# A change to a kernel

A Trainium2 kernel in raw Bass. Each change is traced through the code before it is run; then its result is given, and at the end why.

## The inputs

From the reference program:

~~~python
kernel_name = 'mk_cond_resid_d2_seqx_r8_14b6c7'
~~~

The reference program's inputs, by name, type and shape:

~~~text
x: float32 [64, 32, 512]
itok_B_6_15: int32 [64]
itok_B_3_7: int32 [64]
L0_cond_base_weight: float32 [512, 512]
L0_cond_base_bias: float32 [512]
L0_cond_lora_A_w: float32 [32, 16, 512]
L0_cond_lora_B_w: float32 [32, 512, 16]
L1_cond_A: float32 [8, 512, 16]
L1_cond_B: float32 [8, 16, 512]
~~~

## The kernel

This version passes the check below.

~~~python
from contextlib import ExitStack
import concourse.bass as bass
from concourse import mybir
F32 = mybir.dt.float32
F32R = mybir.dt.float32r
I32 = mybir.dt.int32
U32 = mybir.dt.uint32
ALU = mybir.AluOpType
ACT = mybir.ActivationFunctionType
P = 128
B, S, D = 64, 32, 512
R = 16
N0, N1 = 32, 8
C = D // P
NB = P // S
NBLK = B * S // P
PAIRS = NBLK // 2
WARM_UPS = 8
L0, L1 = 0, 1
HI, LO = 0, 1
GROUPS = (N0 + N1) * R // P
G_COL, BB_COL = D, D + P
ROW = BB_COL + 4
def two_lora_layers(nc, x, ids0, ids1, weight, bias, lora_a, lora_b, l1_a, l1_b, out):
    x_blocks = x.rearrange("(k a) s d -> k (a s) d", a=NB)
    out_blocks = out.rearrange("(k a) s d -> k (a s) d", a=NB)
    ctx = ExitStack()
    with ctx:
        def sb(name, shape, dtype=F32):
            return ctx.enter_context(nc.sbuf_tensor(name, shape, dtype))
        def sem(name):
            return ctx.enter_context(nc.semaphore(name))
        ids = sb("ids", [1, NBLK, 2, NB], I32)
        w_rows = sb("w_rows", [P, C, D])
        a_rows = sb("a_rows", [P, C, D])
        bw_rows = sb("bw_rows", [P, P, R])
        a1_rows = sb("a1_rows", [N1 * C, P, R])
        b1_rows = sb("b1_rows", [P, D])
        bias_all = sb("bias_all", [P, D])
        x_in = sb("x_in", [P, 2, D])
        ident = sb("ident", [P, P])
        batch_mask = sb("batch_mask", [P, NB, S])
        wd = sb("wd", [P, 2, C, P + D + P], F32R)
        table0_rounded = sb("table0_rounded", [P, N0, 2, C, R], F32R)
        table1_rounded = sb("table1_rounded", [P, N1, 2, C, R], F32R)
        bw_cols = sb("bw_cols", [P, C, N0 * R])
        a1_cols = sb("a1_cols", [P, C, N1 * R])
        b1_cols = sb("b1_cols", [P, C, P])
        c1_sum = sb("c1_sum", [P, C, P])
        by_rank_table = sb("by_rank_table", [P, GROUPS, ROW])
        ids_all = sb("ids_all", [P, 2, NBLK, NB], I32)
        ids_all_f = sb("ids_all_f", [P, 2, NBLK, NB])
        rank_mask = sb("rank_mask", [P, 2, NB])
        row_of_rank = sb("row_of_rank", [P, 2, NB], I32)
        row_of_rank_f = sb("row_of_rank_f", [P, 2, NB])
        row_terms = sb("row_terms", [P, NBLK, 2, NB])
        row_sums = sb("row_sums", [P, NBLK])
        rows = sb("rows", [P, NBLK], U32)
        rows_now = [sb("rows_now_even", [P, 1], U32), sb("rows_now_odd", [P, 1], U32)]
        bias_b1_terms = sb("bias_b1_terms", [P, D])
        gathered_rows = sb("gathered_rows", [P, 2, ROW])
        xt = sb("xt", [P, 2, C, 2, P], F32R)
        up_rows = sb("up_rows", [P, 2, 2, D], F32R)
        bb_sel = sb("bb_sel", [P, 2, 1])
        g_sel = sb("g_sel", [P, 2, NB, 2, R])
        u_blocks = sb("u_blocks", [P, P])
        u_own = sb("u_own", [P, P])
        u_sel = sb("u_sel", [P, 2, P], F32R)
        warm = sb("warm", [P, P])
        xb = sb("xb", [P, 2, D])
        y = sb("y", [P, 2, D])
        psum = ctx.enter_context(nc.psum_tensor("psum", [P, 8, D], F32))
        banks = [psum[:, i, :] for i in range(8)]
        U, EDGE_U, XT = 4, 5, 7
        HALF = D // 2
        W_LEFT, D_AT, U_AT = (0, P), (P + D, 0), ((1, HALF), (0, 0))
        def products(slot):
            return psum[:, 2 * slot:2 * slot + 2, W_LEFT[slot]:W_LEFT[slot] + HALF]
        def u_of(slot):
            at_bank, left = U_AT[slot]
            return psum[:, 2 * slot + at_bank, left:left + P]
        by_rank_dram = nc.dram_tensor("by_rank", (GROUPS * P, ROW), F32, kind="Internal").ap()
        ids_in, a_in, bw_in = sem("ids_in"), sem("a_in"), sem("bw_in")
        w_in = [sem("w_in_first"), sem("w_in_second")]
        a1_in, b1_in, bias_all_in = sem("a1_in"), sem("b1_in"), sem("bias_all_in")
        x_loaded = [sem("x_loaded_even"), sem("x_loaded_odd")]
        y_stored = [sem("y_stored_even"), sem("y_stored_odd")]
        pool_step, zeros_ready = sem("pool_step"), sem("zeros_ready")
        ids_all_in, table_stored = sem("ids_all_in"), sem("table_stored")
        gathered = [sem("gathered_even"), sem("gathered_odd")]
        ident_ready, masks_ready = sem("ident_ready"), sem("masks_ready")
        rows_step, rows_ready, rows_now_ready = sem("rows_step"), sem("rows_ready"), sem("rows_now_ready")
        gather_issued = sem("gather_issued")
        filled = sem("filled")
        act_drained = sem("act_drained")
        dve_drained = sem("dve_drained")
        c1_summed, c1_lo_ready = sem("c1_summed"), sem("c1_lo_ready")
        bias_b1_step, bias_b1_ready = sem("bias_b1_step"), sem("bias_b1_ready")
        xt_filled = sem("xt_filled")
        u_filled = sem("u_filled")
        gh_filled = sem("gh_filled")
        out_filled = sem("out_filled")
        xt_hi_ready, xt_lo_ready = sem("xt_hi_ready"), sem("xt_lo_ready")
        up_ready, g_ready = sem("up_ready"), sem("g_ready")
        up_hi_ready, warm_ready = sem("up_hi_ready"), sem("warm_ready")
        u_blocks_ready, u_own_ready = sem("u_blocks_ready"), sem("u_own_ready")
        u_hi_ready, u_ready = sem("u_hi_ready"), sem("u_ready")
        y_ready, xb_ready = sem("y_ready"), sem("xb_ready")
        sel0_ready, sel1_ready = sem("sel0_ready"), sem("sel1_ready")
        FILL_BANKS = 7
        BW_FILL, A1_FILL, B1_FILL, A1_ROWS_FILL, BW_ROWS_FILL = 0, 4, 5, 6, 7
        G_FILL, W_FILL, A_FILL, C1_FILL, FILLS = 11, 12, 16, 20, 21
        BY_ACT = [f for f in range(FILLS) if f not in (B1_FILL, BW_FILL, BW_FILL + 2, BW_ROWS_FILL, BW_ROWS_FILL + 2, G_FILL)]
        BY_DVE = [f for f in range(FILLS) if f not in (A1_FILL, BW_FILL + 1, BW_FILL + 3, A1_ROWS_FILL,
                                                      BW_ROWS_FILL + 1, BW_ROWS_FILL + 3)]
        def bank(f):
            return banks[f % FILL_BANKS]
        def wait_drained(engine, f):
            engine.wait_ge(act_drained, sum(g <= f for g in BY_ACT))
            engine.wait_ge(dve_drained, sum(g <= f for g in BY_DVE))
        block = ctx.enter_context(nc.Block())
        @block.sync
        def _(sp):
            w_view = weight.rearrange("(c p) d -> p c d", p=P)
            half = D // 2
            sp.dma_start(bw_rows[:, :, :], lora_b.rearrange("n (c p) r -> (n c) p r", p=P)).then_inc(bw_in, 16)
            sp.dma_start(a1_rows[:, :, :], l1_a.rearrange("n (c p) r -> (n c) p r", p=P)).then_inc(a1_in, 16)
            sp.dma_start(b1_rows[:, :], l1_b.rearrange("n r d -> (n r) d")).then_inc(b1_in, 16)
            sp.dma_start(w_rows[:, :, 0:half], w_view[:, :, 0:half]).then_inc(w_in[0], 16)
            sp.dma_start(w_rows[:, :, half:D], w_view[:, :, half:D]).then_inc(w_in[1], 16)
            sp.dma_start(bias_all[:, :], bias.rearrange("(a n) -> a n", a=1).to_broadcast([P, D])).then_inc(bias_all_in, 16)
            for layer, ids_of in ((L0, ids0), (L1, ids1)):
                sp.dma_start(ids_all[:, layer, :, :].rearrange("p k b -> p (k b)"),
                             ids_of.rearrange("(a k) -> a k", a=1).to_broadcast([P, B])).then_inc(ids_all_in, 16)
            sp.dma_start(x_in[:, 0, :], x_blocks[0, :, :]).then_inc(x_loaded[0], 16)
            sp.dma_start(a_rows[:, :, :], lora_a.rearrange("(g n) r d -> (n r) g d", g=C)).then_inc(a_in, 16)
            for layer, ids_of in ((L0, ids0), (L1, ids1)):
                sp.dma_start(ids[0:1, :, layer, :],
                             ids_of.rearrange("(a k b) -> a k b", a=1, b=NB)).then_inc(ids_in, 16)
            sp.dma_start(x_in[:, 1, :], x_blocks[1, :, :]).then_inc(x_loaded[1], 16)
            table_view = by_rank_dram.rearrange("(g p) c -> p g c", p=P)
            def store_table(first, last, left, right):
                sp.dma_start(table_view[:, first:last, left:right],
                             by_rank_table[:, first:last, left:right]).then_inc(table_stored, 16)
            wait_drained(sp, A1_ROWS_FILL)
            store_table(GROUPS - 1, GROUPS, 0, D)
            wait_drained(sp, BW_ROWS_FILL + 1)
            store_table(0, 2, 0, D)
            wait_drained(sp, BW_ROWS_FILL + 3)
            store_table(2, 4, 0, D)
            sp.wait_ge(zeros_ready, 2)
            sp.wait_ge(bias_b1_ready, 1)
            wait_drained(sp, G_FILL)
            store_table(0, GROUPS, D, ROW)
            def load(k, slot):
                sp.wait_ge(xt_filled, k - 1)
                sp.wait_ge(xb_ready, k - 1)
                sp.dma_start(x_in[:, slot, :], x_blocks[k, :, :]).then_inc(x_loaded[slot], 16)
            def store(k, slot):
                sp.wait_ge(y_ready, k + 1)
                sp.dma_start(out_blocks[k, :, :], y[:, slot, :]).then_inc(y_stored[slot], 16)
            load(2, 0)
            with sp.Fori(0, PAIRS - 2) as i:
                load(i * 2 + 3, 1)
                store(i * 2, 0)
                load(i * 2 + 4, 0)
                store(i * 2 + 1, 1)
            load(NBLK - 1, 1)
            for k in range(NBLK - 4, NBLK):
                store(k, k % 2)
            for s in range(2):
                sp.wait_ge(y_stored[s], 16 * (NBLK // 2))
        @block.gpsimd
        def _(pool):
            nc.gpsimd.memset(ident[:, :], 0.0).then_inc(pool_step, 1)
            nc.gpsimd.memset(g_sel[:, :, :, :, :], 0.0).then_inc(pool_step, 1)
            nc.gpsimd.memset(rank_mask[:, :, :], 1.0).then_inc(pool_step, 1)
            nc.gpsimd.memset(batch_mask[:, :, :], 1.0).then_inc(pool_step, 1)
            pool.wait_ge(pool_step, 4)
            nc.gpsimd.affine_select(out=ident[:, :], in_=ident[:, :], compare_op=ALU.not_equal, fill=1.0,
                                    base=0, pattern=[[-1, P]], channel_multiplier=1).then_inc(ident_ready, 1)
            nc.gpsimd.iota(row_of_rank[:, :, :], pattern=[[(N0 - 1) * R, 2], [-2 * R, NB]], base=0,
                           channel_multiplier=1).then_inc(pool_step, 1)
            bands = ((rank_mask[:, :, :], [[-R, 2], [-2 * R, NB]], [[R, 2], [2 * R, NB]], R),
                     (batch_mask[:, :, :], [[-S, NB], [0, S]], [[S, NB], [0, S]], S))
            for band, below, above, height in bands:
                nc.gpsimd.affine_select(out=band, in_=band, compare_op=ALU.is_ge, fill=0.0, base=0,
                                        pattern=below, channel_multiplier=1).then_inc(pool_step, 1)
            pool.wait_ge(pool_step, 7)
            for band, below, above, height in bands:
                nc.gpsimd.affine_select(out=band, in_=band, compare_op=ALU.is_ge, fill=0.0, base=height - 1,
                                        pattern=above, channel_multiplier=-1).then_inc(masks_ready, 1)
            for s in range(2):
                nc.gpsimd.affine_select(out=g_sel[:, s, :, :, :], in_=g_sel[:, s, :, :, :],
                                        compare_op=ALU.not_equal, fill=1.0, base=0, pattern=[[-1, P]],
                                        channel_multiplier=1).then_inc(masks_ready, 1)
            nc.gpsimd.memset(by_rank_table[:, :, BB_COL:ROW], 0.0).then_inc(zeros_ready, 1)
            nc.gpsimd.memset(by_rank_table[:, GROUPS - 1, G_COL:BB_COL], 0.0).then_inc(zeros_ready, 1)
            def gather(k, slot, free=True):
                if free:
                    pool.wait_ge(g_ready, k - 1)
                    pool.wait_ge(up_ready, k - 1)
                nc.gpsimd.tensor_copy(rows_now[slot][:, :], rows[:, bass.ds(k, 1)]).then_inc(rows_now_ready, 1)
                pool.wait_ge(rows_now_ready, k + 1)
                pool.sem_inc(gather_issued, 1)
                nc.gpsimd.indirect_dma_start(out=gathered_rows[:, slot, :], out_offset=None, in_=by_rank_dram[:, :],
                                             in_offset=bass.IndirectOffsetOnAxis(ap=rows_now[slot][:, :], axis=0),
                                             ).then_inc(gathered[slot], 16)
            def up_low(k, slot):
                pool.wait_ge(up_hi_ready, k + 1)
                nc.gpsimd.tensor_tensor(out=up_rows[:, slot, LO, :], in0=gathered_rows[:, slot, 0:D],
                                        in1=up_rows[:, slot, HI, :], op=ALU.subtract).then_inc(up_ready, 1)
            def add_bias(k, pair, slot, free=True):
                pool.wait_ge(x_loaded[slot], pair * 16 + 16)
                if free:
                    pool.wait_ge(y_ready, k - 1)
                nc.gpsimd.tensor_tensor(out=xb[:, slot, :], in0=x_in[:, slot, :], in1=bias_all[:, :],
                                        op=ALU.add).then_inc(xb_ready, 1)
            def step(k, slot, next_pair):
                up_low(k, slot)
                gather(k + 2, slot)
                add_bias(k + 1, next_pair, 1 - slot)
            pool.wait_ge(bias_all_in, 16)
            for s in range(2):
                add_bias(s, 0, s, free=False)
            pool.wait_ge(rows_ready, 1)
            pool.wait_ge(table_stored, 4 * 16)
            gather(0, 0, free=False)
            gather(1, 1, free=False)
            up_low(0, 0)
            gather(2, 0)
            with pool.Fori(0, PAIRS - 2) as i:
                step(i * 2 + 1, 1, i + 1)
                step(i * 2 + 2, 0, i + 1)
            step(NBLK - 3, 1, PAIRS - 1)
            up_low(NBLK - 2, 0)
            add_bias(NBLK - 1, PAIRS - 1, 1)
            up_low(NBLK - 1, 1)
        def adapters_of(engine, k, layer):
            _, values = nc.values_load_multi_w_load_instructions(
                ids[0:1, bass.ds(k, 1), layer, :], engines=[engine.engine], min_val=0,
                max_val=(N0, N1)[layer] - 1,
                skip_runtime_bounds_check_because="the inputs index the adapter tables")
            return values
        @block.tensor
        def _(pe):
            def fill_room(f):
                if f >= FILL_BANKS:
                    wait_drained(pe, f - FILL_BANKS)
            pe.wait_ge(warm_ready, 1)
            for _ in range(WARM_UPS):
                nc.tensor.matmul(banks[XT][:, 0:P], warm[:, :], warm[:, :], start=True, stop=True)
            pe.wait_ge(ident_ready, 1)
            pe.wait_ge(bw_in, 16)
            for q in range(4):
                for r in range(4):
                    last = nc.tensor.transpose(bank(BW_FILL + q)[:, r * P:(r + 1) * P], bw_rows[:, :, 4 * q + r],
                                               ident[:, :])
                last.then_inc(filled, 1)
            pe.wait_ge(a1_in, 16)
            for r in range(R):
                last = nc.tensor.transpose(bank(A1_FILL)[:, r * N1 * C:(r + 1) * N1 * C], a1_rows[:, :, r],
                                           ident[0:N1 * C, 0:N1 * C])
            last.then_inc(filled, 1)
            pe.wait_ge(b1_in, 16)
            for c in range(C):
                last = nc.tensor.transpose(bank(B1_FILL)[:, c * P:(c + 1) * P], b1_rows[:, c * P:(c + 1) * P],
                                           ident[:, :])
            last.then_inc(filled, 1)
            wait_drained(pe, A1_FILL)
            for c in range(C):
                last = nc.tensor.transpose(bank(A1_ROWS_FILL)[:, c * P:(c + 1) * P], a1_cols[:, c, :], ident[:, :])
            last.then_inc(filled, 1)
            for g in range(4):
                fill_room(BW_ROWS_FILL + g)
                for c in range(C):
                    last = nc.tensor.transpose(bank(BW_ROWS_FILL + g)[:, c * P:(c + 1) * P],
                                               bw_cols[:, c, g * P:(g + 1) * P], ident[:, :])
                last.then_inc(filled, 1)
            wait_drained(pe, B1_FILL)
            for g in range(4):
                for oc in range(C):
                    last = nc.tensor.matmul(bank(G_FILL)[:, g * P:(g + 1) * P], bw_cols[:, oc, g * P:(g + 1) * P],
                                            b1_cols[:, oc, :], start=(oc == 0), stop=(oc == C - 1))
            last.then_inc(filled, 1)
            for c in range(C):
                fill_room(W_FILL + c)
                if c % 2 == 0:
                    pe.wait_ge(w_in[c // 2], 16)
                for oc in range(C):
                    last = nc.tensor.transpose(bank(W_FILL + c)[:, oc * P:(oc + 1) * P],
                                               w_rows[:, oc, c * P:(c + 1) * P], ident[:, :])
                last.then_inc(filled, 1)
            def transpose_x(pair, slot):
                pe.wait_ge(x_loaded[slot], pair * 16 + 16)
                for c in range(C):
                    last = nc.tensor.transpose(banks[XT][:, c * P:(c + 1) * P], x_in[:, slot, c * P:(c + 1) * P],
                                               ident[:, :])
                last.then_inc(xt_filled, 1)
            transpose_x(0, 0)
            pe.wait_ge(a_in, 16)
            for g in range(4):
                fill_room(A_FILL + g)
                for c in range(C):
                    last = nc.tensor.transpose(bank(A_FILL + g)[:, c * P:(c + 1) * P],
                                               a_rows[:, g, c * P:(c + 1) * P], ident[:, :])
                last.then_inc(filled, 1)
            fill_room(C1_FILL)
            for c in range(C):
                for oc in range(C):
                    last = nc.tensor.matmul(bank(C1_FILL)[:, c * P:(c + 1) * P], w_rows[:, oc, c * P:(c + 1) * P],
                                            b1_cols[:, oc, :], start=(oc == 0), stop=(oc == C - 1))
            last.then_inc(filled, 1)
            HALVES = ((HI, HI), (HI, LO), (LO, HI))
            def base(k, slot, chunks, with_d=True):
                left = W_LEFT[slot]
                regions = [(left, left + HALF, P), (left, left + HALF, P + HALF)]
                if with_d:
                    at_bank, at = U_AT[slot]
                    start = min(at, left)
                    regions[at_bank] = (start, start + HALF + P, min(D_AT[slot], P + at_bank * HALF))
                for c in chunks:
                    for n, (x_part, w_part) in enumerate(HALVES):
                        for half, (start, end, col) in enumerate(regions):
                            last = nc.tensor.matmul(psum[:, 2 * slot + half, start:end], xt[:, slot, c, x_part, :],
                                                    wd[:, w_part, c, col:col + end - start],
                                                    start=(c == 0 and n == 0), stop=(c == C - 1 and n == 2))
                if with_d and C - 1 in chunks:
                    last.then_inc(u_filled, 1)
            def edge_d(slot):
                for c in range(C):
                    for n, (x_part, d_part) in enumerate(HALVES):
                        last = nc.tensor.matmul(banks[EDGE_U][:, 0:P], xt[:, slot, c, x_part, :],
                                                wd[:, d_part, c, D_AT[slot]:D_AT[slot] + P],
                                                start=(c == 0 and n == 0), stop=(c == C - 1 and n == 2))
                last.then_inc(u_filled, 1)
            def wait_x(k):
                pe.wait_ge(xt_hi_ready, k + 1)
                pe.wait_ge(xt_lo_ready, k + 1)
            def wait_d(k):
                pe.wait_ge(sel0_ready, k + 1)
                pe.wait_ge(sel1_ready, k + 1)
            def add_gh(k, slot):
                pe.wait_ge(u_own_ready, k + 1)
                pe.wait_ge(g_ready, k + 1)
                nc.tensor.matmul(banks[U][:, 0:P], g_sel[:, slot, :, :, :], u_own[:, :],
                                 start=True, stop=True).then_inc(gh_filled, 1)
            def up(k, slot):
                pe.wait_ge(up_ready, k + 1)
                pe.wait_ge(u_ready, k + 1)
                for half in range(2):
                    for u_part, r_part in HALVES:
                        last = nc.tensor.matmul(products(slot)[:, half, :], u_sel[:, u_part, :],
                                                up_rows[:, slot, r_part, half * HALF:(half + 1) * HALF],
                                                start=False, stop=True, skip_group_check=True)
                last.then_inc(out_filled, 1)
            def step(pair, slot, y_free=True):
                k = pair * 2 + slot
                wait_x(k)
                transpose_x(pair + slot, 1 - slot)
                wait_d(k)
                if y_free:
                    pe.wait_ge(y_ready, k - 1)
                base(k, slot, [0])
                add_gh(k - 1, 1 - slot)
                base(k, slot, range(1, C - 1))
                up(k - 1, 1 - slot)
                base(k, slot, [C - 1])
            wait_drained(pe, A_FILL + 1)
            wait_x(0)
            transpose_x(0, 1)
            base(0, 0, range(C), with_d=False)
            wait_d(0)
            edge_d(0)
            pe.wait_ge(masks_ready, 4)
            step(0, 1, y_free=False)
            with pe.Fori(1, PAIRS - 1) as i:
                step(i, 0)
                step(i, 1)
            step(PAIRS - 1, 0)
            wait_x(NBLK - 1)
            wait_d(NBLK - 1)
            pe.wait_ge(y_ready, NBLK - 2)
            edge_d(1)
            add_gh(NBLK - 2, 0)
            base(NBLK - 1, 1, range(0, C // 2), with_d=False)
            up(NBLK - 2, 0)
            add_gh(NBLK - 1, 1)
            base(NBLK - 1, 1, range(C // 2, C), with_d=False)
            up(NBLK - 1, 1)
        def by_adapter(fill, n):
            return bank(fill)[:, :].rearrange("p (c n r) -> p n c r", c=C, n=n)
        def by_rank(fill, n):
            return bank(fill)[:, :].rearrange("p (r n c) -> p c n r", n=n, c=C)
        def ranks_of_bw(q):
            return bw_cols[:, :, :].rearrange("p c (n r) -> p c n r", r=R)[:, :, :, 4 * q:4 * q + 4]
        def selected(slot, b, layer):
            col = D_AT[slot] + (b * 2 + layer) * R
            return wd[:, :, :, col:col + R]
        @block.scalar
        def _(act):
            def copy(dst, src):
                return nc.scalar.activation(dst, src, ACT.Copy)
            for q in (1, 3):
                act.wait_ge(filled, BW_FILL + q + 1)
                copy(ranks_of_bw(q), by_rank(BW_FILL + q, N0)).then_inc(act_drained, 1)
            act.wait_ge(filled, A1_FILL + 1)
            copy(a1_cols[:, :, :].rearrange("p c (n r) -> p c n r", r=R), by_rank(A1_FILL, N1)).then_inc(act_drained, 1)
            act.wait_ge(filled, A1_ROWS_FILL + 1)
            copy(by_rank_table[:, GROUPS - 1, 0:D], bank(A1_ROWS_FILL)[:, :]).then_inc(act_drained, 1)
            for g in (1, 3):
                act.wait_ge(filled, BW_ROWS_FILL + g + 1)
                copy(by_rank_table[:, g, 0:D], bank(BW_ROWS_FILL + g)[:, :]).then_inc(act_drained, 1)
            for c in range(C):
                act.wait_ge(filled, W_FILL + c + 1)
                copy(wd[:, HI, c, P:P + D], bank(W_FILL + c)[:, :]).then_inc(act_drained, 1)
            def xt_high(k, slot, free=True):
                act.wait_ge(xt_filled, k + 1)
                if free:
                    act.wait_ge(u_filled, k - 1)
                copy(xt[:, slot, :, HI, :], banks[XT].rearrange("p (c m) -> p c m", c=C)).then_inc(xt_hi_ready, 1)
            def select(k, slot, free=True):
                if free:
                    act.wait_ge(u_filled, k - 1)
                n0 = adapters_of(act, k, L0)
                for b in range(NB):
                    last = copy(selected(slot, b, L0), table0_rounded[:, bass.ds(n0[b], 1), :, :, :])
                last.then_inc(sel0_ready, 1)
            def up_high(k, slot, pair, free=True):
                act.wait_ge(gathered[slot], pair * 16 + 16)
                if free:
                    act.wait_ge(u_filled, k)
                copy(up_rows[:, slot, HI, :], gathered_rows[:, slot, 0:D]).then_inc(up_hi_ready, 1)
            def u_high(k):
                act.wait_ge(gh_filled, k + 1)
                copy(u_sel[:, HI, :], banks[U][:, 0:P]).then_inc(u_hi_ready, 1)
            def step(k, slot, pair):
                up_high(k, slot, pair)
                xt_high(k + 1, 1 - slot)
                u_high(k - 1)
                select(k + 1, 1 - slot)
            xt_high(0, 0, free=False)
            for g in range(4):
                act.wait_ge(filled, A_FILL + g + 1)
                copy(table0_rounded[:, g * 8:g * 8 + 8, 0, :, :], by_adapter(A_FILL + g, 8)).then_inc(act_drained, 1)
            act.wait_ge(ids_in, 32)
            wait_drained(act, A_FILL + 3)
            for s in range(2):
                select(s, s, free=False)
            act.wait_ge(c1_summed, 1)
            copy(table1_rounded[:, :, 0, :, :],
                 c1_sum[:, :, :].rearrange("p c (n r) -> p n c r", r=R)).then_inc(act_drained, 1)
            xt_high(1, 1, free=False)
            up_high(0, 0, 0, free=False)
            with act.Fori(0, PAIRS - 1) as i:
                step(i * 2 + 1, 1, i)
                step(i * 2 + 2, 0, i + 1)
            up_high(NBLK - 1, 1, PAIRS - 1)
            u_high(NBLK - 2)
            u_high(NBLK - 1)
        @block.vector
        def _(dve):
            nc.vector.memset(warm[:, :], 0.0).then_inc(warm_ready, 1)
            def low(dst, whole, high):
                return nc.vector.tensor_tensor(out=dst, in0=whole, in1=high, op=ALU.subtract)
            for q in (0, 2):
                dve.wait_ge(filled, BW_FILL + q + 1)
                nc.vector.tensor_copy(ranks_of_bw(q), by_rank(BW_FILL + q, N0)).then_inc(dve_drained, 1)
            dve.wait_ge(filled, B1_FILL + 1)
            nc.vector.tensor_copy(b1_cols[:, :, :],
                                  bank(B1_FILL)[:, :].rearrange("p (c m) -> p c m", c=C)).then_inc(dve_drained, 1)
            for g in (0, 2):
                dve.wait_ge(filled, BW_ROWS_FILL + g + 1)
                nc.vector.tensor_copy(by_rank_table[:, g, 0:D], bank(BW_ROWS_FILL + g)[:, :]).then_inc(dve_drained, 1)
            dve.wait_ge(bias_all_in, 16)
            dve.wait_ge(b1_in, 16)
            nc.vector.tensor_tensor(out=bias_b1_terms[:, :], in0=b1_rows[:, :], in1=bias_all[:, :],
                                    op=ALU.mult).then_inc(bias_b1_step, 1)
            dve.wait_ge(bias_b1_step, 1)
            dve.wait_ge(zeros_ready, 2)
            nc.vector.reduce_sum(by_rank_table[:, GROUPS - 1, BB_COL:BB_COL + 1], bias_b1_terms[:, :],
                                 axis=mybir.AxisListType.X).then_inc(bias_b1_ready, 1)
            dve.wait_ge(ids_all_in, 32)
            nc.vector.tensor_copy(ids_all_f[:, :, :, :], ids_all[:, :, :, :]).then_inc(rows_step, 1)
            dve.wait_ge(masks_ready, 2)
            nc.vector.tensor_copy(row_of_rank_f[:, :, :], row_of_rank[:, :, :]).then_inc(rows_step, 1)
            dve.wait_ge(rows_step, 2)
            for layer in (L0, L1):
                nc.vector.scalar_tensor_tensor(
                    out=row_terms[:, :, layer, :], in0=ids_all_f[:, layer, :, :], scalar=float(R),
                    in1=row_of_rank_f[:, layer, :].unsqueeze(1).to_broadcast([P, NBLK, NB]),
                    op0=ALU.mult, op1=ALU.add).then_inc(rows_step, 1)
            dve.wait_ge(rows_step, 4)
            for layer in (L0, L1):
                nc.vector.tensor_tensor(
                    out=row_terms[:, :, layer, :], in0=row_terms[:, :, layer, :],
                    in1=rank_mask[:, layer, :].unsqueeze(1).to_broadcast([P, NBLK, NB]),
                    op=ALU.mult).then_inc(rows_step, 1)
            dve.wait_ge(rows_step, 6)
            nc.vector.reduce_sum(row_sums[:, :], row_terms[:, :, :, :].rearrange("p k t b -> p k (t b)"),
                                 axis=mybir.AxisListType.X).then_inc(rows_step, 1)
            dve.wait_ge(rows_step, 7)
            nc.vector.tensor_copy(rows[:, :], row_sums[:, :]).then_inc(rows_ready, 1)
            dve.wait_ge(filled, G_FILL + 1)
            nc.vector.tensor_copy(by_rank_table[:, 0:4, G_COL:BB_COL],
                                  bank(G_FILL)[:, :].rearrange("p (g m) -> p g m", m=P)).then_inc(dve_drained, 1)
            for c in range(C):
                dve.wait_ge(act_drained, sum(g <= W_FILL + c for g in BY_ACT))
                low(wd[:, LO, c, P:P + D], bank(W_FILL + c)[:, :], wd[:, HI, c, P:P + D]).then_inc(dve_drained, 1)
            def xt_low(k, slot):
                dve.wait_ge(xt_hi_ready, k + 1)
                low(xt[:, slot, :, LO, :], banks[XT].rearrange("p (c m) -> p c m", c=C),
                    xt[:, slot, :, HI, :]).then_inc(xt_lo_ready, 1)
            def select(k, slot, n1, free=True):
                if free:
                    dve.wait_ge(u_filled, k - 1)
                for b in range(NB):
                    last = nc.vector.tensor_copy(selected(slot, b, L1), table1_rounded[:, bass.ds(n1[b], 1), :, :, :])
                last.then_inc(sel1_ready, 1)
            def select_g(slot, n1, pair):
                dve.wait_ge(gathered[slot], pair * 16 + 16)
                nc.vector.tensor_copy(bb_sel[:, slot, :], gathered_rows[:, slot, BB_COL:BB_COL + 1])
                for b in range(NB):
                    ranks = slice(2 * R * b, 2 * R * b + R)
                    last = nc.vector.tensor_copy(g_sel[ranks, slot, b, L1, :],
                                                 gathered_rows[ranks, slot, bass.ds(n1[b] * R + G_COL, R)])
                last.then_inc(g_ready, 1)
            def transpose_u(k, slot, source=None):
                dve.wait_ge(u_filled, k + 1)
                nc.vector.transpose(out=u_blocks[:, :], in_=u_of(slot) if source is None else source).then_inc(u_blocks_ready, 1)
                dve.wait_ge(u_blocks_ready, k + 1)
                dve.wait_ge(g_ready, k + 1)
                nc.vector.scalar_tensor_tensor(out=u_own[:, :], in0=u_blocks[:, :], scalar=bb_sel[:, slot, :],
                                               in1=batch_mask[:, :, :].rearrange("p b s -> p (b s)"),
                                               op0=ALU.add, op1=ALU.mult).then_inc(u_own_ready, 1)
            def u_split(k):
                dve.wait_ge(u_hi_ready, k + 1)
                low(u_sel[:, LO, :], banks[U][:, 0:P], u_sel[:, HI, :]).then_inc(u_ready, 1)
            def finish(k, pair, slot, stored=True):
                dve.wait_ge(out_filled, k + 1)
                dve.wait_ge(xb_ready, k + 1)
                if stored:
                    dve.wait_ge(y_stored[slot], pair * 16)
                nc.vector.tensor_tensor(out=y[:, slot, :].rearrange("p (h n) -> p h n", h=2), in0=products(slot),
                                        in1=xb[:, slot, :].rearrange("p (h n) -> p h n", h=2),
                                        op=ALU.add).then_inc(y_ready, 1)
            def step(k, slot, last_pair, next_pair, stored=True, source=None):
                transpose_u(k - 1, 1 - slot, source)
                xt_low(k + 1, 1 - slot)
                n1 = adapters_of(dve, k + 1, L1)
                u_split(k - 1)
                select(k + 1, 1 - slot, n1)
                select_g(1 - slot, n1, next_pair)
                finish(k - 1, last_pair, 1 - slot, stored)
            xt_low(0, 0)
            for g in range(4):
                dve.wait_ge(act_drained, sum(h <= A_FILL + g for h in BY_ACT))
                low(table0_rounded[:, g * 8:g * 8 + 8, 1, :, :], by_adapter(A_FILL + g, 8),
                    table0_rounded[:, g * 8:g * 8 + 8, 0, :, :]).then_inc(dve_drained, 1)
            dve.wait_ge(dve_drained, sum(g <= B1_FILL for g in BY_DVE))
            dve.wait_ge(filled, C1_FILL + 1)
            nc.vector.tensor_tensor(out=c1_sum[:, :, :], in0=bank(C1_FILL)[:, :].rearrange("p (c m) -> p c m", c=C),
                                    in1=b1_cols[:, :, :], op=ALU.add).then_inc(c1_summed, 1)
            dve.wait_ge(c1_summed, 1)
            dve.wait_ge(act_drained, sum(g <= C1_FILL for g in BY_ACT))
            low(table1_rounded[:, :, 1, :, :], c1_sum[:, :, :].rearrange("p c (n r) -> p n c r", r=R),
                table1_rounded[:, :, 0, :, :]).then_inc(c1_lo_ready, 1)
            dve.wait_ge(c1_lo_ready, 1)
            dve.sem_inc(dve_drained, 1)
            xt_low(1, 1)
            dve.wait_ge(ids_in, 32)
            dve.wait_ge(masks_ready, 4)
            n1_of_first = [adapters_of(dve, s, L1) for s in range(2)]
            for s in range(2):
                select(s, s, n1_of_first[s], free=False)
            for s in range(2):
                select_g(s, n1_of_first[s], 0)
            step(1, 1, 0, 1, stored=False, source=banks[EDGE_U][:, 0:P])
            step(2, 0, 0, 1, stored=False)
            with dve.Fori(1, PAIRS - 1) as i:
                step(i * 2 + 1, 1, i, i + 1)
                step(i * 2 + 2, 0, i, i + 1)
            transpose_u(NBLK - 2, 0)
            u_split(NBLK - 2)
            dve.wait_ge(gh_filled, NBLK - 1)
            transpose_u(NBLK - 1, 1, banks[EDGE_U][:, 0:P])
            finish(NBLK - 2, PAIRS - 1, 0)
            u_split(NBLK - 1)
            finish(NBLK - 1, PAIRS - 1, 1)
_INPUTS = ["x", "itok_B_6_15", "itok_B_3_7", "L0_cond_base_weight", "L0_cond_base_bias",
           "L0_cond_lora_A_w", "L0_cond_lora_B_w", "L1_cond_A", "L1_cond_B"]
def kernel(**inputs):
    import numpy as np
    import concourse.bacc as bacc
    from concourse.bass_utils import run_bass_kernel_spmd
    nc = bacc.Bacc("TRN2", target_bir_lowering=False, num_devices=1)
    arrays, args = {}, []
    for name in _INPUTS:
        a = np.ascontiguousarray(inputs[name])
        arrays[f"in_{name}"] = a
        args.append(nc.dram_tensor(f"in_{name}", a.shape, mybir.dt.from_np(a.dtype), kind="ExternalInput").ap())
    out = nc.dram_tensor("out", (B, S, D), F32, kind="ExternalOutput").ap()
    two_lora_layers(nc, *args, out)
    return run_bass_kernel_spmd(nc, [arrays], core_ids=[0]).results[0]["out"]
~~~

## The check

Each version is built for the chip and then run in the instruction-level simulator with its race detector on. The run must end, and the outputs must be finite and agree with the reference within bounds. A version can fail by a data race, a semaphore race, a deadlock, NaN or inf, wrong values, a read of memory that it has not written, or a refusal by the build. The simulator fills memory that was never written with NaN and refuses most reads of bytes that still belong to an earlier tile.

## Change 1, to the kernel above

~~~diff
--- before.py
+++ after.py
@@ -44,10 +44,11 @@
         table0_rounded = sb("table0_rounded", [P, N0, 2, C, R], F32R)
         table1_rounded = sb("table1_rounded", [P, N1, 2, C, R], F32R)
         bw_cols = sb("bw_cols", [P, C, N0 * R])
-        a1_cols = sb("a1_cols", [P, C, N1 * R])
         b1_cols = sb("b1_cols", [P, C, P])
         c1_sum = sb("c1_sum", [P, C, P])
-        by_rank_table = sb("by_rank_table", [P, GROUPS, ROW])
+        bw_by_rank = sb("bw_by_rank", [P, R, P])
+        a1_by_rank = sb("a1_by_rank", [N1 * C, R, P])
+        row_ends = sb("row_ends", [P, GROUPS, ROW - D])
         ids_all = sb("ids_all", [P, 2, NBLK, NB], I32)
         ids_all_f = sb("ids_all_f", [P, 2, NBLK, NB])
         rank_mask = sb("rank_mask", [P, 2, NB])
@@ -89,6 +90,7 @@
         ids_all_in, table_stored = sem("ids_all_in"), sem("table_stored")
         gathered = [sem("gathered_even"), sem("gathered_odd")]
         ident_ready, masks_ready = sem("ident_ready"), sem("masks_ready")
+        act_by_rank_ready, dve_by_rank_ready = sem("act_by_rank_ready"), sem("dve_by_rank_ready")
         rows_step, rows_ready, rows_now_ready = sem("rows_step"), sem("rows_ready"), sem("rows_now_ready")
         gather_issued = sem("gather_issued")
         filled = sem("filled")
@@ -108,13 +110,11 @@
         y_ready, xb_ready = sem("y_ready"), sem("xb_ready")
         sel0_ready, sel1_ready = sem("sel0_ready"), sem("sel1_ready")
         FILL_BANKS = 7
-        BW_FILL, A1_FILL, B1_FILL, A1_ROWS_FILL, BW_ROWS_FILL = 0, 4, 5, 6, 7
-        G_FILL, W_FILL, A_FILL, C1_FILL, FILLS = 11, 12, 16, 20, 21
-        BY_ACT = [f for f in range(FILLS) if f not in (B1_FILL, BW_FILL, BW_FILL + 2, BW_ROWS_FILL, BW_ROWS_FILL + 2, G_FILL)]
-        BY_DVE = [f for f in range(FILLS) if f not in (A1_FILL, BW_FILL + 1, BW_FILL + 3, A1_ROWS_FILL,
-                                                      BW_ROWS_FILL + 1, BW_ROWS_FILL + 3)]
+        BW_FILL, B1_FILL, G_FILL, W_FILL, A_FILL, C1_FILL, FILLS = 0, 4, 5, 6, 10, 14, 15
+        BY_ACT = [f for f in range(FILLS) if f not in (BW_FILL, BW_FILL + 2, B1_FILL, G_FILL)]
+        BY_DVE = [f for f in range(FILLS) if f not in (BW_FILL + 1, BW_FILL + 3)]
         def bank(f):
-            return banks[f % FILL_BANKS]
+            return banks[(f + EDGE_U - C1_FILL) % FILL_BANKS]
         def wait_drained(engine, f):
             engine.wait_ge(act_drained, sum(g <= f for g in BY_ACT))
             engine.wait_ge(dve_drained, sum(g <= f for g in BY_DVE))
@@ -138,20 +138,17 @@
                 sp.dma_start(ids[0:1, :, layer, :],
                              ids_of.rearrange("(a k b) -> a k b", a=1, b=NB)).then_inc(ids_in, 16)
             sp.dma_start(x_in[:, 1, :], x_blocks[1, :, :]).then_inc(x_loaded[1], 16)
-            table_view = by_rank_dram.rearrange("(g p) c -> p g c", p=P)
-            def store_table(first, last, left, right):
-                sp.dma_start(table_view[:, first:last, left:right],
-                             by_rank_table[:, first:last, left:right]).then_inc(table_stored, 16)
-            wait_drained(sp, A1_ROWS_FILL)
-            store_table(GROUPS - 1, GROUPS, 0, D)
-            wait_drained(sp, BW_ROWS_FILL + 1)
-            store_table(0, 2, 0, D)
-            wait_drained(sp, BW_ROWS_FILL + 3)
-            store_table(2, 4, 0, D)
+            for n, by_rank_part, row in ((N0, bw_by_rank, 0), (N1, a1_by_rank, N0 * R)):
+                done = 1 if n == N0 else 2
+                sp.wait_ge(act_by_rank_ready, done)
+                sp.wait_ge(dve_by_rank_ready, done)
+                for c in range(C):
+                    view = by_rank_dram[row:row + n * R, c * P:(c + 1) * P].rearrange("(n r) o -> n r o", r=R)
+                    sp.dma_start(view, by_rank_part[bass.ds(c, n, step=C), :, :]).then_inc(table_stored, 16)
             sp.wait_ge(zeros_ready, 2)
             sp.wait_ge(bias_b1_ready, 1)
             wait_drained(sp, G_FILL)
-            store_table(0, GROUPS, D, ROW)
+            sp.dma_start(by_rank_dram.rearrange("(g p) c -> p g c", p=P)[:, :, D:ROW], row_ends[:, :, :]).then_inc(table_stored, 16)
             def load(k, slot):
                 sp.wait_ge(xt_filled, k - 1)
                 sp.wait_ge(xb_ready, k - 1)
@@ -194,8 +191,8 @@
                 nc.gpsimd.affine_select(out=g_sel[:, s, :, :, :], in_=g_sel[:, s, :, :, :],
                                         compare_op=ALU.not_equal, fill=1.0, base=0, pattern=[[-1, P]],
                                         channel_multiplier=1).then_inc(masks_ready, 1)
-            nc.gpsimd.memset(by_rank_table[:, :, BB_COL:ROW], 0.0).then_inc(zeros_ready, 1)
-            nc.gpsimd.memset(by_rank_table[:, GROUPS - 1, G_COL:BB_COL], 0.0).then_inc(zeros_ready, 1)
+            nc.gpsimd.memset(row_ends[:, :, BB_COL - D:ROW - D], 0.0).then_inc(zeros_ready, 1)
+            nc.gpsimd.memset(row_ends[:, GROUPS - 1, 0:P], 0.0).then_inc(zeros_ready, 1)
             def gather(k, slot, free=True):
                 if free:
                     pool.wait_ge(g_ready, k - 1)
@@ -224,7 +221,7 @@
             for s in range(2):
                 add_bias(s, 0, s, free=False)
             pool.wait_ge(rows_ready, 1)
-            pool.wait_ge(table_stored, 4 * 16)
+            pool.wait_ge(table_stored, (2 * C + 1) * 16)
             gather(0, 0, free=False)
             gather(1, 1, free=False)
             up_low(0, 0)
@@ -257,26 +254,11 @@
                     last = nc.tensor.transpose(bank(BW_FILL + q)[:, r * P:(r + 1) * P], bw_rows[:, :, 4 * q + r],
                                                ident[:, :])
                 last.then_inc(filled, 1)
-            pe.wait_ge(a1_in, 16)
-            for r in range(R):
-                last = nc.tensor.transpose(bank(A1_FILL)[:, r * N1 * C:(r + 1) * N1 * C], a1_rows[:, :, r],
-                                           ident[0:N1 * C, 0:N1 * C])
-            last.then_inc(filled, 1)
             pe.wait_ge(b1_in, 16)
             for c in range(C):
                 last = nc.tensor.transpose(bank(B1_FILL)[:, c * P:(c + 1) * P], b1_rows[:, c * P:(c + 1) * P],
                                            ident[:, :])
             last.then_inc(filled, 1)
-            wait_drained(pe, A1_FILL)
-            for c in range(C):
-                last = nc.tensor.transpose(bank(A1_ROWS_FILL)[:, c * P:(c + 1) * P], a1_cols[:, c, :], ident[:, :])
-            last.then_inc(filled, 1)
-            for g in range(4):
-                fill_room(BW_ROWS_FILL + g)
-                for c in range(C):
-                    last = nc.tensor.transpose(bank(BW_ROWS_FILL + g)[:, c * P:(c + 1) * P],
-                                               bw_cols[:, c, g * P:(g + 1) * P], ident[:, :])
-                last.then_inc(filled, 1)
             wait_drained(pe, B1_FILL)
             for g in range(4):
                 for oc in range(C):
@@ -404,13 +386,10 @@
             for q in (1, 3):
                 act.wait_ge(filled, BW_FILL + q + 1)
                 copy(ranks_of_bw(q), by_rank(BW_FILL + q, N0)).then_inc(act_drained, 1)
-            act.wait_ge(filled, A1_FILL + 1)
-            copy(a1_cols[:, :, :].rearrange("p c (n r) -> p c n r", r=R), by_rank(A1_FILL, N1)).then_inc(act_drained, 1)
-            act.wait_ge(filled, A1_ROWS_FILL + 1)
-            copy(by_rank_table[:, GROUPS - 1, 0:D], bank(A1_ROWS_FILL)[:, :]).then_inc(act_drained, 1)
-            for g in (1, 3):
-                act.wait_ge(filled, BW_ROWS_FILL + g + 1)
-                copy(by_rank_table[:, g, 0:D], bank(BW_ROWS_FILL + g)[:, :]).then_inc(act_drained, 1)
+            act.wait_ge(bw_in, 16)
+            copy(bw_by_rank[:, 0:R // 2, :], bw_rows[:, :, 0:R // 2].rearrange("p o r -> p r o")).then_inc(act_by_rank_ready, 1)
+            act.wait_ge(a1_in, 16)
+            copy(a1_by_rank[:, 0:R // 2, :], a1_rows[:, :, 0:R // 2].rearrange("p o r -> p r o")).then_inc(act_by_rank_ready, 1)
             for c in range(C):
                 act.wait_ge(filled, W_FILL + c + 1)
                 copy(wd[:, HI, c, P:P + D], bank(W_FILL + c)[:, :]).then_inc(act_drained, 1)
@@ -419,10 +398,9 @@
                 if free:
                     act.wait_ge(u_filled, k - 1)
                 copy(xt[:, slot, :, HI, :], banks[XT].rearrange("p (c m) -> p c m", c=C)).then_inc(xt_hi_ready, 1)
-            def select(k, slot, free=True):
+            def select(k, slot, n0, free=True):
                 if free:
                     act.wait_ge(u_filled, k - 1)
-                n0 = adapters_of(act, k, L0)
                 for b in range(NB):
                     last = copy(selected(slot, b, L0), table0_rounded[:, bass.ds(n0[b], 1), :, :, :])
                 last.then_inc(sel0_ready, 1)
@@ -438,19 +416,20 @@
                 up_high(k, slot, pair)
                 xt_high(k + 1, 1 - slot)
                 u_high(k - 1)
-                select(k + 1, 1 - slot)
+                select(k + 1, 1 - slot, adapters_of(act, k + 1, L0))
+            act.wait_ge(ids_in, 32)
             xt_high(0, 0, free=False)
             for g in range(4):
                 act.wait_ge(filled, A_FILL + g + 1)
                 copy(table0_rounded[:, g * 8:g * 8 + 8, 0, :, :], by_adapter(A_FILL + g, 8)).then_inc(act_drained, 1)
-            act.wait_ge(ids_in, 32)
-            wait_drained(act, A_FILL + 3)
-            for s in range(2):
-                select(s, s, free=False)
+            first_n0 = [adapters_of(act, s, L0) for s in range(2)]
             act.wait_ge(c1_summed, 1)
             copy(table1_rounded[:, :, 0, :, :],
                  c1_sum[:, :, :].rearrange("p c (n r) -> p n c r", r=R)).then_inc(act_drained, 1)
+            wait_drained(act, A_FILL + 3)
+            select(0, 0, first_n0[0], free=False)
             xt_high(1, 1, free=False)
+            select(1, 1, first_n0[1], free=False)
             up_high(0, 0, 0, free=False)
             with act.Fori(0, PAIRS - 1) as i:
                 step(i * 2 + 1, 1, i)
@@ -469,16 +448,19 @@
             dve.wait_ge(filled, B1_FILL + 1)
             nc.vector.tensor_copy(b1_cols[:, :, :],
                                   bank(B1_FILL)[:, :].rearrange("p (c m) -> p c m", c=C)).then_inc(dve_drained, 1)
-            for g in (0, 2):
-                dve.wait_ge(filled, BW_ROWS_FILL + g + 1)
-                nc.vector.tensor_copy(by_rank_table[:, g, 0:D], bank(BW_ROWS_FILL + g)[:, :]).then_inc(dve_drained, 1)
+            dve.wait_ge(bw_in, 16)
+            nc.vector.tensor_copy(bw_by_rank[:, R // 2:R, :],
+                                  bw_rows[:, :, R // 2:R].rearrange("p o r -> p r o")).then_inc(dve_by_rank_ready, 1)
+            dve.wait_ge(a1_in, 16)
+            nc.vector.tensor_copy(a1_by_rank[:, R // 2:R, :],
+                                  a1_rows[:, :, R // 2:R].rearrange("p o r -> p r o")).then_inc(dve_by_rank_ready, 1)
             dve.wait_ge(bias_all_in, 16)
             dve.wait_ge(b1_in, 16)
             nc.vector.tensor_tensor(out=bias_b1_terms[:, :], in0=b1_rows[:, :], in1=bias_all[:, :],
                                     op=ALU.mult).then_inc(bias_b1_step, 1)
             dve.wait_ge(bias_b1_step, 1)
             dve.wait_ge(zeros_ready, 2)
-            nc.vector.reduce_sum(by_rank_table[:, GROUPS - 1, BB_COL:BB_COL + 1], bias_b1_terms[:, :],
+            nc.vector.reduce_sum(row_ends[:, GROUPS - 1, BB_COL - D:BB_COL - D + 1], bias_b1_terms[:, :],
                                  axis=mybir.AxisListType.X).then_inc(bias_b1_ready, 1)
             dve.wait_ge(ids_all_in, 32)
             nc.vector.tensor_copy(ids_all_f[:, :, :, :], ids_all[:, :, :, :]).then_inc(rows_step, 1)
@@ -502,7 +484,7 @@
             dve.wait_ge(rows_step, 7)
             nc.vector.tensor_copy(rows[:, :], row_sums[:, :]).then_inc(rows_ready, 1)
             dve.wait_ge(filled, G_FILL + 1)
-            nc.vector.tensor_copy(by_rank_table[:, 0:4, G_COL:BB_COL],
+            nc.vector.tensor_copy(row_ends[:, 0:N0 * R // P, 0:P],
                                   bank(G_FILL)[:, :].rearrange("p (g m) -> p g m", m=P)).then_inc(dve_drained, 1)
             for c in range(C):
                 dve.wait_ge(act_drained, sum(g <= W_FILL + c for g in BY_ACT))
@@ -558,6 +540,8 @@
                 low(table0_rounded[:, g * 8:g * 8 + 8, 1, :, :], by_adapter(A_FILL + g, 8),
                     table0_rounded[:, g * 8:g * 8 + 8, 0, :, :]).then_inc(dve_drained, 1)
             dve.wait_ge(dve_drained, sum(g <= B1_FILL for g in BY_DVE))
+            dve.wait_ge(ids_in, 32)
+            first_n1 = [adapters_of(dve, s, L1) for s in range(2)]
             dve.wait_ge(filled, C1_FILL + 1)
             nc.vector.tensor_tensor(out=c1_sum[:, :, :], in0=bank(C1_FILL)[:, :].rearrange("p (c m) -> p c m", c=C),
                                     in1=b1_cols[:, :, :], op=ALU.add).then_inc(c1_summed, 1)
@@ -567,14 +551,11 @@
                 table1_rounded[:, :, 0, :, :]).then_inc(c1_lo_ready, 1)
             dve.wait_ge(c1_lo_ready, 1)
             dve.sem_inc(dve_drained, 1)
+            select(0, 0, first_n1[0], free=False)
             xt_low(1, 1)
-            dve.wait_ge(ids_in, 32)
-            dve.wait_ge(masks_ready, 4)
-            n1_of_first = [adapters_of(dve, s, L1) for s in range(2)]
+            select(1, 1, first_n1[1], free=False)
             for s in range(2):
-                select(s, s, n1_of_first[s], free=False)
-            for s in range(2):
-                select_g(s, n1_of_first[s], 0)
+                select_g(s, first_n1[s], 0)
             step(1, 1, 0, 1, stored=False, source=banks[EDGE_U][:, 0:P])
             step(2, 0, 0, 1, stored=False)
             with dve.Fori(1, PAIRS - 1) as i:
~~~

### Trace

1. Hunks in order.
 - Buffers: `a1_cols` and `by_rank_table` go; `bw_by_rank`, `a1_by_rank` and `row_ends` come.
 - Semaphores: `act_by_rank_ready` and `dve_by_rank_ready` are added.
 - Fills: 21 become 15, with a new `bank(f)` and new `BY_ACT`, `BY_DVE`.
 - SP: eight column-block stores plus one `row_ends` store.
 - Pool: memsets go to `row_ends`; the `table_stored` wait becomes `(2 * C + 1) * 16`.
 - PE: the A1, A1_ROWS and BW_ROWS transposes are removed.
 - ACT: by-rank copies added; `select` takes `n0`; the prologue is reordered.
 - DVE: by-rank copies added; `ids_in` moved earlier; `masks_ready, 4` removed; the selects interleave with `xt_low(1, 1)`.

2. Banks. (f + 5 - 14) mod 7 puts BW 0..3 in banks 5, 6, 0, 1; B1 in 2; G in 3; W 6..9 in 4, 5, 6, 0; A 10..13 in 1, 2, 3, 4; C1 in 5. Bank 7 stays XT. B1 and G have no `fill_room`, and both are below 7, so each is the first use of its bank. W starts at f=6, also a first use. f=7 waits for f=0, f=9 for f=2, f=12 for G, f=14 for f=7. Each reuse waits for the fill that last held its bank.

3. Do the drain counts match? `BY_ACT` is {1, 3, 6..14}, 11 entries. ACT emits two BW, four W, four A and one table1 copy, in that order. `BY_DVE` is {0, 2, 4..14}, 13 entries. DVE emits two BW, B1, G, four W, four A and `dve.sem_inc(dve_drained, 1)`. PE increments `filled` as BW 1..4, B1 5, G 6, W 7..10, A 11..14, C1 15, matching every `filled` wait.

4. From fills to the main phase. `wait_drained(pe, A_FILL + 1)` means f <= 11, so banks 0 (f=9) and 1 (f=10) are free for `base(0, 0, ...)`. `edge_d(0)` writes bank 5, which holds C1. Is DVE's C1 read finished? `wait_d(0)` needs `sel1_ready` 1, and DVE raises that in `select(0, ...)` after `c1_summed` and `c1_lo_ready`. ACT's C1 drain reads `c1_sum` in SBUF, not the bank. `base(1, 1)` uses banks 2 and 3 (f=11, 12) and follows `wait_d(1)`; ACT's select stands behind `wait_drained(act, A_FILL + 3)`, which covers both engines through f=13. That same wait frees bank 4 for `add_gh(0)`. No bank is written under a reader.

5. Can the new prologue order stall? ACT's early `ids_in` wait depends only on SP loads issued before any SP wait. ACT drains A, then waits `c1_summed`. DVE reaches that sum after `xt_low(0, 0)` and the A lows, which need only ACT copies already issued; PE's C1 matmuls need f <= 7 drained. DVE's wait for 11 ACT drains is met by ACT's table1 copy. ACT then needs `dve_drained` 12, which DVE has reached before `c1_summed`. ACT does `select(0)`, then `xt_high(1, 1)` on `xt_filled` 2; PE issues that transpose before `wait_d(0)`. DVE does `select(0)`, then `xt_low(1, 1)` on `xt_hi_ready` 2. PE's `step(0, 1)` then needs both second selects, which follow. The order terminates.

6. Selection data. `wd` slot 0 occupies columns 640..767, slot 1 columns 0..127; `base(0, 0, with_d=False)` reads 128..639, so `select(1)` cannot disturb it. `table0_rounded` has both parts after the drain wait. `table1_rounded` HI is behind `act_drained` 11 and LO behind `c1_lo_ready` when DVE selects. The eight values of `first_n0` are read after `ids_in` 32.

7. Table layout. `bw_rows` partition n*4+c holds lora_b[n, c*128+o, r]; `bw_by_rank` permutes each partition to [r, o]. ACT writes ranks 0..7 and DVE 8..15, disjoint. The source `bass.ds(c, n, step=C)` takes partitions c, c+4, ..., c+124 for n=32; shape [32, 16, 128]. The target is rows 0..511, columns c*128..c*128+127, viewed n, r, o: row n*16+r, as the old transposes produced. A1: rows 512..639, partitions c..c+28, shape [8, 16, 128]. The partition step sits in dim 0, where the Trainium skill's DMA page says the partition is taken; the SBUF page states the step-of-one-row rule for compute engines, and the compute copies here do keep partition step one.

8. Who writes those bytes before SP reads? `done` is 1 for BW and 2 for A1, on one semaphore per engine; each engine issues BW first. The copies wait `bw_in` and `a1_in` 16. SBUF to SBUF fp32 copies with a strided input are legal on both engines.

9. `row_ends` is [128, 5, 132]. Pool zeroes 128..131 of all groups and 0..127 of group 4; DVE writes 0..127 of groups 0..3 and column 128 of group 4, the latter after `zeros_ready` 2. SP waits `zeros_ready`, `bias_b1_ready` and G drained. Every byte is written, and the nine stores cover all 640 x 644 elements disjointly. Pool's wait of 144 equals 9 x 16, the full total, so the shared semaphore cannot pass early.

10. The removed `dve.wait_ge(masks_ready, 4)`. `select_g` writes `g_sel`, which Pool's two `affine_select` instructions also write. Is that still ordered? DVE still executes `dve.wait_ge(zeros_ready, 2)`, raised by Pool memsets issued after them. The TensorE page gives strict FIFO per Q7 core and the GPSIMD page completion only when all eight cores are done, so a completed later instruction implies each core finished its earlier share. Further, `gathered[slot]` comes from a gather issued after `rows_now_ready`, again raised by a later Pool instruction. `batch_mask` keeps its `masks_ready` 2 wait, and PE keeps 4. The order survives transitively.

11. Leftovers. `a1_cols`, `by_rank_table` and the A1/BW_ROWS names have no remaining use. `a1_in` is still waited on by ACT and DVE. Space: 14,928 bytes leave and 19,024 arrive per partition, about 4 KiB net; the large buffers sum to roughly 160 KiB, well short of the limit.

12. Weighing: no certain fault was found. The riskiest new access is DVE's write of `g_sel` without its own mask wait, closed by `dve.wait_ge(zeros_ready, 2)` and the gather chain. Next is the stepped-partition store, closed by its step being in dim 0. The forecast is a pass, with residual doubt on how strictly the detector credits the Pool ordering.

Verdict before the run: it passes the check (chance of passing: 86 in 100).

### Result

The version passed the check.

## Why change 1 passed

A near version failed with a semaphore race:

~~~text
SemaphoreRace: SP (I-66) waits for semaphore $120 by_rank_ready >= 2, which can be met by Activation (I-717) (incremented it to 1), Activation (I-719) (incremented it to 2) and also by DVE (I-969) (incremented it to 3), DVE (I-971) (incremented it to 4): on hardware the wait may pass after either.
~~~

From that version to this one:

~~~diff
--- before.py
+++ after.py
@@ -91,5 +91,5 @@
         gathered = [sem("gathered_even"), sem("gathered_odd")]
         ident_ready, masks_ready = sem("ident_ready"), sem("masks_ready")
-        by_rank_ready = sem("by_rank_ready")
+        act_by_rank_ready, dve_by_rank_ready = sem("act_by_rank_ready"), sem("dve_by_rank_ready")
         rows_step, rows_ready, rows_now_ready = sem("rows_step"), sem("rows_ready"), sem("rows_now_ready")
         gather_issued = sem("gather_issued")
@@ -139,8 +139,8 @@
                              ids_of.rearrange("(a k b) -> a k b", a=1, b=NB)).then_inc(ids_in, 16)
             sp.dma_start(x_in[:, 1, :], x_blocks[1, :, :]).then_inc(x_loaded[1], 16)
-            sp.wait_ge(by_rank_ready, 2)
             for n, by_rank_part, row in ((N0, bw_by_rank, 0), (N1, a1_by_rank, N0 * R)):
-                if n == N1:
-                    sp.wait_ge(by_rank_ready, 4)
+                done = 1 if n == N0 else 2
+                sp.wait_ge(act_by_rank_ready, done)
+                sp.wait_ge(dve_by_rank_ready, done)
                 for c in range(C):
                     view = by_rank_dram[row:row + n * R, c * P:(c + 1) * P].rearrange("(n r) o -> n r o", r=R)
@@ -388,7 +388,7 @@
                 copy(ranks_of_bw(q), by_rank(BW_FILL + q, N0)).then_inc(act_drained, 1)
             act.wait_ge(bw_in, 16)
-            copy(bw_by_rank[:, 0:R // 2, :], bw_rows[:, :, 0:R // 2].rearrange("p o r -> p r o")).then_inc(by_rank_ready, 1)
+            copy(bw_by_rank[:, 0:R // 2, :], bw_rows[:, :, 0:R // 2].rearrange("p o r -> p r o")).then_inc(act_by_rank_ready, 1)
             act.wait_ge(a1_in, 16)
-            copy(a1_by_rank[:, 0:R // 2, :], a1_rows[:, :, 0:R // 2].rearrange("p o r -> p r o")).then_inc(by_rank_ready, 1)
+            copy(a1_by_rank[:, 0:R // 2, :], a1_rows[:, :, 0:R // 2].rearrange("p o r -> p r o")).then_inc(act_by_rank_ready, 1)
             for c in range(C):
                 act.wait_ge(filled, W_FILL + c + 1)
@@ -451,8 +451,8 @@
             dve.wait_ge(bw_in, 16)
             nc.vector.tensor_copy(bw_by_rank[:, R // 2:R, :],
-                                  bw_rows[:, :, R // 2:R].rearrange("p o r -> p r o")).then_inc(by_rank_ready, 1)
+                                  bw_rows[:, :, R // 2:R].rearrange("p o r -> p r o")).then_inc(dve_by_rank_ready, 1)
             dve.wait_ge(a1_in, 16)
             nc.vector.tensor_copy(a1_by_rank[:, R // 2:R, :],
-                                  a1_rows[:, :, R // 2:R].rearrange("p o r -> p r o")).then_inc(by_rank_ready, 1)
+                                  a1_rows[:, :, R // 2:R].rearrange("p o r -> p r o")).then_inc(dve_by_rank_ready, 1)
             dve.wait_ge(bias_all_in, 16)
             dve.wait_ge(b1_in, 16)
~~~

The fragile place is the SP store of `bw_by_rank`: two engines fill it, ACT `[:, 0:R // 2, :]` and DVE `[:, R // 2:R, :]`, and the store reads all 16 ranks. Both engines then fill `a1_by_rank` the same way, with no order between them.

In the near version all four copies incremented one semaphore, and SP waited for `by_rank_ready, 2`. The message names the danger: Activation alone takes it to 2 with its two copies, or the DVE's two increments alone meet the wait. A count of 2 may therefore mean that ACT finished BW and A1 while DVE had not written ranks 8 to 15, and the BW stores would likely send unwritten bytes. That the checker rejects such a wait comes from the message; that a bare total does not say which engine arrived follows from the code.

Here SP waits `act_by_rank_ready, done` and `dve_by_rank_ready, done`. Each has one incrementing engine, which issues BW before A1, so 1 stands for the BW half and 2 for the A1 half.

The dropped `masks_ready, 4` wait on DVE is covered by `dve.wait_ge(zeros_ready, 2)`, raised by Pool memsets issued after the `g_sel` selects. Pool's wait for 144 is the whole total of nine stores, so completion order among them does not matter.

The trace in hindsight. The forecast was right. Step 8 decided it: one semaphore per engine, BW issued first on each; it did not spell out that a shared count could be met by ACT alone. Recounts agree on the banks, the 11 and 13 drains, 9 x 16 = 144, and 14,928 bytes against 19,024.

Step 11 is false in "roughly 160 KiB": the SBUF buffers sum to about 152 KiB, which leaves the conclusion standing. The result settles the doubt of step 12 about Pool ordering for the simulator's detector only; no chip run was made. No step rested on left-out lines.

To carry over. When one engine fills half of a buffer and another engine the other half, check that each wait counts one engine's increments, or waits for the full total, or that every increment it does not count is ordered after the wait or after the increments it counts, so that one engine's later work cannot stand in for the other's missing half.
